# A change to a kernel

A Trainium2 kernel in raw Bass. Each change is traced through the code before it is run; then its result is given, and at the end why.

## The inputs

From the reference program:

~~~python
kernel_name = 'mk_vit_tower_cls_d1_tok_img512_r4_650008'
~~~

The reference program's inputs, by name, type and shape:

~~~text
x: float32 [64, 3, 224, 224]
cls_tok: float32 [1, 1, 128]
L0_tok_W_main: float32 [64, 768]
L0_tok_b_main: float32 [64]
L0_tok_W_sx: float32 [16, 768]
L0_tok_b_sx: float32 [16]
L0_tok_W_sy: float32 [16, 768]
L0_tok_b_sy: float32 [16]
L0_tok_ln_g: float32 [128]
L0_tok_ln_b: float32 [128]
L0_attn_w_qkv: float32 [384, 128]
L0_attn_w_proj: float32 [128, 128]
L0_attn_b_proj: float32 [128]
L0_ffn_router_w: float32 [64, 128]
L0_ffn_bias: float32 [64]
L0_ffn_shared_w_gate: float32 [2, 64, 128]
L0_ffn_shared_w_up: float32 [2, 64, 128]
L0_ffn_shared_w_down: float32 [2, 128, 64]
L0_ffn_w_gate: float32 [64, 64, 128]
L0_ffn_w_up: float32 [64, 64, 128]
L0_ffn_w_down: float32 [64, 128, 64]
~~~

## The kernel

This version passes the check below. Parts that the changes do not touch are left out, as marked.

~~~python
from contextlib import ExitStack
import concourse.bass as bass
from concourse import mybir
F32 = mybir.dt.float32
F32R = mybir.dt.float32r
BF16 = mybir.dt.bfloat16
ALU = mybir.AluOpType
ACT = mybir.ActivationFunctionType
AX_X = mybir.AxisListType.X
D = 128
HEADS, HD = 8, 16
PS, HP = 16, 8
GRID = 14
NTOK = 1 + GRID * GRID
PAIR = 2 * NTOK
COLS = PAIR + 2
T = 99
START = [0, T, NTOK, NTOK + T]
WIDTH = [T, NTOK - T, T, NTOK - T]
EXPERTS, TOPK, F = 64, 6, 64
ROUTED = EXPERTS // 2
UNITS = ROUTED + 1
EPS = 1e-5
GATE_EPS = 1e-9
LOWEST = -104.0
FILLER = -1e30
# ... lines 27 to 33 stand in the diff
    PAIRS = B // 2
    CAPACITY = float(max(1, int(B * NTOK * TOPK * 2.0 / EXPERTS)))
    with ExitStack() as ctx:
        def sb(name, shape, dt=F32):
            return ctx.enter_context(nc.sbuf_tensor(name, shape, dt))
        def sem(name):
            return ctx.enter_context(nc.semaphore(name))
        def sems(name, n):
            return [sem(f"{name}{i}") for i in range(n)]
        gate_ps = ctx.enter_context(nc.psum_tensor("gate_ps", [128, 512], F32))
        up_ps = ctx.enter_context(nc.psum_tensor("up_ps", [128, 512], F32))
        share_ps = ctx.enter_context(nc.psum_tensor("share_ps", [128, 512], F32))
        y_ps = ctx.enter_context(nc.psum_tensor("y_ps", [128, 512], F32))
        A = ctx.enter_context(nc.psum_tensor("A", [128, 4, 512], F32))
        SCORES = A[0:T, 0:2, 0:PAIR].rearrange("p a (h k) -> p a h k", h=2)
        conv_sb = sb("conv_sb", [96, HP, 128])
        conv_bias = sb("conv_bias", [128, 1])
        mask_sb = sb("mask_sb", [128, 2])
        perm_sb = sb("perm_sb", [128, 128])
        id_sb = sb("id_sb", [128, 128])
# ... lines 54 to 57 left out
        brout_sb = sb("brout_sb", [T, EXPERTS])
# ... lines 59 to 61 left out
        wr_sb = sb("wr_sb", [128, EXPERTS])
        before_sb = sb("before_sb", [T, 2, T], BF16)
        half_neg = sb("half_neg", [T, 4])
        gate_hi = sb("gate_hi", [128, UNITS, 128], F32R)
        gate_lo = sb("gate_lo", [128, UNITS, 128], F32R)
        up_hi = sb("up_hi", [128, UNITS, 128], F32R)
        up_lo = sb("up_lo", [128, UNITS, 128], F32R)
        down_sb = sb("down_sb", [128, UNITS, 128])
        stage = down_sb[:].rearrange("p u m -> p (u m)")
        select_sb = sb("select_sb", [128, ROUTED, 128], F32R)
        image = sb("image", [96, 2 * GRID, GRID * PS])
        raw = sb("raw", [128, COLS])
        pad_y = sb("pad_y", [128, 2, 16, 16])
        pad_x = sb("pad_x", [128, 2, 16, 16])
# ... lines 76 to 80 left out
        xn = sb("xn", [T, 4, 128])
        xT1 = sb("xT1", [128, COLS])
        q_sb = sb("q_sb", [128, 2, COLS])
        k_sb = sb("k_sb", [128, 2, 4, PAIR])
        v_sb = sb("v_sb", [T, 4, HEADS, 32])
        negmax = sb("negmax", [T, 8, 4])
        sums = sb("sums", [T, 4, HEADS])
        rinv = sb("rinv", [T, 4, HEADS])
        out_sb = sb("out_sb", [T, 4, 128])
        rwide = [xn, out_sb]
        prob = sb("prob", [T, 4, NTOK + 1])
        probT = sb("probT", [T, 2, 2, 4, T])
        heads = sb("heads", [128, 2, COLS])
# ... lines 94 to 96 left out
        xT2 = sb("xT2", [128, COLS])
        logit = sb("logit", [T, 4, EXPERTS])
        lmax = sb("lmax", [T, 4])
        shifted = sb("shifted", [T, 4, EXPERTS + 2])
        marked = sb("marked", [T, 4, EXPERTS + 2])
        top8 = sb("top8", [T, 4, 8])
        topr = sb("topr", [T, 4, 8])
        chosen = sb("chosen", [T, 4, EXPERTS], BF16)
        expl = sb("expl", [T, 4, EXPERTS])
        expc = expl
        zsum = sb("zsum", [T, 3, 4])
        rden = sb("rden", [T, 4])
        slot = logit
        kept = marked[:, :, 0:EXPERTS]
        counts = sb("counts", [T, EXPERTS])
        share_tok = sb("share_tok", [T, 4, 128], F32R)
        share_sb = sb("share_sb", [128, PAIR], F32R)
        x_hi = sb("x_hi", [128, PAIR], F32R)
# ... lines 115 to 121 stand in the diff
        split_step = sem("split_step")
        presets = sem("presets")
        image_in = sem("image_in")
        conv_done = sem("conv_done")
        conv_read = sem("conv_read")
        raw_step = sem("raw_step")
        raw_ready = sem("raw_ready")
        raw_t = sem("raw_t")
        bn_done = sems("bn_done", 3)
        var_ready = sems("var_ready", 3)
        eps_added = sems("eps_added", 3)
        rstd_ready = sems("rstd_ready", 3)
        z_ready = sem("z_ready")
# ... lines 135 to 141 left out
        qk_done = sems("qk_done", 4)
        qk_ready = sems("qk_ready", 4)
        v_done = sem("v_done")
        v_ready = sem("v_ready")
# ... lines 146 to 148 left out
        pt_done = [sems("pt_done_a", 8), sems("pt_done_b", 8)]
        pt_ready = [sems("pt_ready_a", 8), sems("pt_ready_b", 8)]
        pv_done = sems("pv_done", 8)
        pv_read = sems("pv_read", 8)
# ... lines 153 to 158 left out
        xn2_ready = sem("xn2_ready")
        xn2_t = sem("xn2_t")
        xT2_ready = sem("xT2_ready")
# ... lines 162 to 172 left out
        x_hi_ready = sem("x_hi_ready")
        x_lo_ready = sem("x_lo_ready")
        resid_copied = sem("resid_copied")
        gate_done = sem("gate_done")
        up_done = sem("up_done")
        share_done = sem("share_done")
        tanh_done = sem("tanh_done")
        silu_done = sem("silu_done")
        gated_done = sem("gated_done")
        hidden_done = sem("hidden_done")
        y_done = sem("y_done")
        y_read = sem("y_read")
        y_t = sem("y_t")
        out_added = sem("out_added")
        out_stored = sem("out_stored")
        out_free = sem("out_free")
        NCONST = 17
        x_view = x.rearrange("(p b) c (t y) x -> p c y b t x", b=2, y=PS)
        out_view = out.rearrange("(p b) t d -> p t b d", b=2)
        IMAGE = 12 * 16
        STORED = 2 * 16
        def combo(c):
            return c // 4, c // 2 % 2, c % 2
# ... lines 196 to 208 stand in the diff
            for dst, src in ((conv_sb[:], conv_w.rearrange("p (a b) -> p a b", a=HP)),
                             (conv_bias[:], conv_b), (mask_sb[:], masks), (perm_sb[:], perm),
                             (id_sb[:], ident), (cls_sb[:], cls_tok),
                             (wqk_sb[:], w_qk.rearrange("p (a b) -> p a b", a=4)), (wv_sb[:], w_v),
                             (wp_sb[:], w_p.rearrange("p (a b) -> p a b", a=2)), (wr_sb[:], w_r),
                             (before_f, before.rearrange("p (a b) -> p a b", a=2))):
                sp.dma_start(dst, src).then_inc(consts_in, 16)
            def load_image(p):
                for g in range(2):
                    w = GRID * PS - HP * g
                    for c in range(3):
                        for b in range(2):
                            sp.dma_start(image[48 * g + 16 * c:48 * g + 16 * c + 16, GRID * b:GRID * (b + 1), 0:w],
                                         x_view[p, c, :, b, :, HP * g:HP * g + w]).then_inc(image_in, 16)
            load_image(0)
            for dst, src in ((lng_sb, ln_g), (lnb_sb, ln_b), (bproj_sb, b_proj), (brout_sb, b_r)):
                sp.dma_start(dst[:], src).then_inc(consts_in, 16)
# ... lines 226 to 229 left out
            sp.dma_start(stage[:, 0:ROUTED * 128], select).then_inc(stage_in, 16)
            sp.wait_ge(split_step, 5)
            sp.dma_start(stage, w_down).then_inc(weights_in, 16)
            sp.wait_ge(conv_done, 1)
            load_image(1)
            def store(p):
                sp.wait_ge(out_added, p + 1 + CREDITS_Y)
                for half in range(2):
                    w = WIDTH[half]
                    sp.dma_start(out_view[p, T * half:T * half + w],
                                 out_sb[0:w].rearrange("t (b h) d -> t h b d", h=2)[:, half]
# ... lines 241 to 243 left out
            with sp.Fori(0, PAIRS - 2) as p:
                sp.wait_ge(conv_done, p + 2)
                load_image(p + 2)
                store(p)
            store(PAIRS - 2)
            store(PAIRS - 1)
        @block.tensor
        def _(pe):
            mm, tr = nc.tensor.matmul, nc.tensor.transpose
            ident_t = id_sb[0:T, 0:T]
            def conv(lo, hi):
                for px in range(lo, hi):
                    last = mm(A[:, 0, 0:2 * GRID * GRID].rearrange("p (t x) -> p t x", x=GRID),
                              conv_sb[:, px, :],
                              image[:].rearrange("p t (x q) -> p t x q", q=PS)[:, :, :, px],
                              start=(px == 0), stop=(px == HP - 1))
                return last
            def tokens_to_features(dst, src):
                for j in range(4):
                    w = WIDTH[j]
                    last = tr(dst[:, START[j]:START[j] + w], src[0:w, j, :], id_sb[0:w, 0:w])
                return last
            def scores(c):
                b, g, half = combo(c)
                j = 2 * b + half
                for r in range(4):
                    last = mm(SCORES[:, r // 2, r % 2], q_sb[:, g, START[j]:START[j] + T],
                              k_sb[:, g, r, NTOK * b:NTOK * (b + 1)], start=True, stop=True)
                last.then_inc(scores_done[c], 1)
            def transpose_probs(c, kt):
                for r in range(4):
                    last = tr(A[0:T, 2, T * r:T * (r + 1)], prob[:, r, T * kt:T * kt + T], ident_t)
                last.then_inc(pt_done[kt][c], 1)
            def weigh_values(c):
                b, g, half = combo(c)
                for r in range(4):
                    for kt in range(2):
                        w = WIDTH[kt]
                        last = mm(A[32 * r:32 * r + 32, 3, 0:T],
# ... lines 283 to 302 stand in the diff
                        pe.wait_ge(xT1_ready, v)
                    for n in (2 * (u - 7), 2 * (u - 7) + 1):
                        mm(A[:, (3 + n) % 4, 0:PAIR], wqk_sb[:, n, :], xT1[:, 0:PAIR],
                           start=True, stop=True).then_inc(qk_done[n], 1)
                if u == 9:
                    pe.wait_ge(qk_ready[0], v)
                    for j in range(4):
                        last = mm(A[0:T, 3, 128 * j:128 * j + 128], xT1[:, START[j]:START[j] + T], wv_sb[:],
                                  start=True, stop=True)
                    last.then_inc(v_done, 1)
                if 11 <= u < 19:
                    c = u - 11
                    pe.wait_ge(exp_done[c], v)
                    if c:
                        pe.wait_ge(pt_ready[1][c - 1], v)
                    transpose_probs(c, 0)
                if 10 <= u < 18:
                    if u == 10:
                        for n in range(4):
# ... lines 322 to 359 stand in the diff
                            kind = 0 if i == j else 1
                            last = mm(A[0:T, 2, EXPERTS * j:EXPERTS * (j + 1)], before_sb[0:WIDTH[i], kind, :],
                                      chosen[0:WIDTH[i], i, :], start=(i == 0), stop=(i == min(j, 3)))
                    last.then_inc(rank_done, 1)
                if u == 31:
                    pe.wait_ge(share_tok_ready, v)
                    tokens_to_features(A[:, 3, :], share_tok[:].bitcast(F32)).then_inc(share_t, 1)
            def expert_in(i, n1, v):
                if i == 0:
                    pe.wait_ge(x_lo_ready, v)
                pe.wait_ge(silu_done, n1)
                for w, xs, s, e in ((gate_hi, x_lo, True, False), (gate_lo, x_hi, False, False),
                                    (gate_hi, x_hi, False, True)):
                    last = mm(gate_ps[:, 0:PAIR], w[:, i, :], xs[:], start=s, stop=e)
                last.then_inc(gate_done, 1)
                pe.wait_ge(gated_done, n1)
                for w, xs, s, e in ((up_hi, x_lo, True, False), (up_lo, x_hi, False, False),
                                    (up_hi, x_hi, False, True)):
                    last = mm(up_ps[:, 0:PAIR], w[:, i, :], xs[:], start=s, stop=e)
                last.then_inc(up_done, 1)
                if i == 0:
                    pe.wait_ge(share_sb_ready, v)
                pe.wait_ge(hidden_done, n1)
                if i < ROUTED:
                    mm(share_ps[:, 0:PAIR], select_sb[:, i, :], share_sb[:], start=True, stop=True
                       ).then_inc(share_done, 1)
                else:
                    pe.nop().then_inc(share_done, 1)
            def expert_out(i):
                last = mm(y_ps[:, 0:PAIR], down_sb[:, i, :], hidden[:, i % 3, :],
                          start=(i == 0), stop=(i == UNITS - 1))
                if i == UNITS - 1:
                    last.then_inc(y_done, 1)
            def experts_and_attention(v, base, v_next, pixels):
# ... lines 394 to 400 stand in the diff
                pe.wait_ge(hidden_done, base + (UNITS + 1))
# ... lines 402 to 443 stand in the diff
                    act.wait_ge(max_ready[c], v)
                    if c:
                        act.wait_ge(pt_done[1][c - 1], v)
                    for r in range(4):
                        last = go(prob[:, r, 0:NTOK], SCORES[:, r // 2, r % 2], ACT.Exp,
# ... lines 449 to 460 stand in the diff
            def hand_over(v, units):
                act.wait_ge(up_done, units)
                act.wait_ge(xT2_ready, v)
                go(x_hi[:], xT2[:, 0:PAIR], ACT.Copy).then_inc(x_hi_ready, 1)
                act.wait_ge(share_t, v)
                go(share_sb[:], A[:, 3, 0:PAIR], ACT.Copy).then_inc(share_sb_ready, 1)
            def read_y(v):
                act.wait_ge(y_done, v)
                go(y_sb[:, 0:PAIR], y_ps[:, 0:PAIR], ACT.Copy).then_inc(y_read, 1)
# ... lines 470 to 485 stand in the diff
        @block.vector
        def _(dve):
            V = nc.vector
            def statistics(k, src, v):
                for j in range(4):
                    last = V.bn_stats(bn[:, k, j, :], src[:, j, :])
                last.then_inc(bn_done[k], 1)
                hold(dve, bn_done[k], v)
                for j in range(4):
                    last = V.bn_aggr(mv[:, k, j, :], bn[:, k, j, :])
                last.then_inc(var_ready[k], 1)
            def normalise(k, dst, src, v):
                dve.wait_ge(rstd_ready[k], v)
                for j in range(4):
                    last = V.tensor_scalar(dst[:, j, :], src[:, j, :], mv[:, k, j, 0:1], rstd[:, k, j:j + 1],
# ... lines 501 to 537 stand in the diff
                    j = 2 * b + half
# ... lines 539 to 552 stand in the diff
                        for j in range(4):
# ... lines 554 to 578 stand in the diff
                    V.tensor_reduce(lmax[:], logit[:], AX_X, ALU.max).then_inc(route_step, 1)
                    dve.wait_ge(route_step, route + 2)
                    V.tensor_tensor(logit[:], logit[:], lmax[:].unsqueeze(2).to_broadcast([T, 4, EXPERTS]),
                                    ALU.subtract).then_inc(route_step, 1)
# ... lines 583 to 589 stand in the diff
                    last.then_inc(route_step, 1)
                    dve.wait_ge(route_step, route + 4)
                    V.tensor_copy(topr[:, :, 0:TOPK], top8[:, :, 0:TOPK]).then_inc(route_step, 1)
                    hold(dve, route_step, route + 5)
# ... lines 594 to 608 stand in the diff
                    V.scalar_tensor_tensor(zsum[:, 2, :], zsum[:, 0, :], GATE_EPS, zsum[:, 1, :], ALU.mult, ALU.add
                                           ).then_inc(route_step, 1)
                    dve.wait_ge(route_step, route + 10)
                    V.reciprocal(rden[:], zsum[:, 2, :]).then_inc(rden_ready, 1)
                if u == 29:
                    dve.wait_ge(rank_done, v)
                    V.tensor_tensor(slot[:], A[0:T, 2, 0:4 * EXPERTS].rearrange("p (j e) -> p j e", j=4),
                                    counts[:].unsqueeze(1).to_broadcast([T, 4, EXPERTS]), ALU.add
                                    ).then_inc(route_step, 1)
                    dve.wait_ge(route_step, route + 11)
                    V.tensor_tensor(counts[:], A[0:T, 2, 4 * EXPERTS:5 * EXPERTS], counts[:], ALU.add)
                    V.scalar_tensor_tensor(kept, slot[:], CAPACITY, expc[:], ALU.is_lt, ALU.mult
                                           ).then_inc(route_step, 1)
                    dve.wait_ge(route_step, route + 12)
                    dve.wait_ge(rden_ready, v)
                    V.tensor_tensor(slot[:], kept, rden[:].unsqueeze(2).to_broadcast([T, 4, EXPERTS]), ALU.mult
                                    ).then_inc(route_step, 1)
                if u == 30:
                    dve.wait_ge(route_step, route + 13)
                    V.tensor_copy(share_tok[:, :, 0:EXPERTS], slot[:]).then_inc(share_hi, 1)
                    dve.wait_ge(share_hi, v)
                    V.tensor_tensor(share_tok[:, :, EXPERTS:], slot[:], share_tok[:, :, 0:EXPERTS].bitcast(F32),
                                    ALU.subtract).then_inc(share_tok_ready, 1)
            def expert(i, n2):
                h = hidden[:, i % 3, :]
                dve.wait_ge(tanh_done, n2)
                V.scalar_tensor_tensor(h, tanh[:, i % 2, :], 1.0, gate_ps[:, 0:PAIR], ALU.add, ALU.mult
                                       ).then_inc(silu_done, 1)
# ... lines 637 to 650 stand in the diff
            V.memset(topr[:], FILLER)
            V.memset(shifted[:], FILLER)
            V.memset(half_neg[:], -0.5).then_inc(presets, 4)
            dve.sem_inc(silu_done, 1)
            dve.sem_inc(gated_done, 1)
            dve.sem_inc(hidden_done, 1)
            dve.sem_inc(gate_done, 1)
            dve.sem_inc(up_done, 1)
            dve.sem_inc(share_done, 1)
            dve.sem_inc(out_added, CREDITS_Y)
            dve.sem_inc(out_free, CREDITS_Y)
            dve.sem_inc(resid_copied, 1)
            dve.wait_ge(consts_in, 16 * 15)
            V.tensor_copy(before_sb[:], before_f).then_inc(presets, 1)
            dve.wait_ge(presets, 5)
            for n, (hi, lo) in enumerate(((gate_hi, gate_lo), (up_hi, up_lo))):
                flat = hi[:].rearrange("p u m -> p (u m)")
                dve.wait_ge(stage_in, 16 * (n + 1))
                V.tensor_copy(flat, stage).then_inc(split_step, 1)
                dve.wait_ge(split_step, 2 * n + 1)
                V.tensor_tensor(lo[:].rearrange("p u m -> p (u m)"), stage, flat.bitcast(F32), ALU.subtract
                                ).then_inc(split_step, 1)
            dve.wait_ge(stage_in, 48)
# ... lines 674 to 686 stand in the diff
        @block.gpsimd
        def _(pool):
            G = nc.gpsimd
            def root(k, v):
                hold(pool, var_ready[k], v)
# ... lines 692 to 712 stand in the diff
                    pool.wait_ge(scaled, v)
                    G.tensor_tensor(h0[:], xn[:], lnb_sb[:].unsqueeze(1).to_broadcast([T, 4, 128]), ALU.add).then_inc(shifted_h0, 1)
# ... lines 715 to 730 stand in the diff
                pool.wait_ge(h1_ready, v)
                hold(pool, out_added, v + 1)
# ... lines 733 to 749 stand in the diff
    from concourse.bass_utils import run_bass_kernel_spmd as run
    a = {k: np.asarray(v) for k, v in inputs.items()}
    f4 = np.float32
    P = PS
    main = a["L0_tok_W_main"].reshape(64, 3, P, 2, HP).transpose(3, 1, 2, 4, 0)
    sy = a["L0_tok_W_sy"].reshape(16, 3, P, 2, HP).transpose(3, 1, 2, 4, 0)
    sx = a["L0_tok_W_sx"].reshape(16, 3, P, 2, HP).transpose(3, 1, 2, 4, 0)
    conv = np.zeros((2, 3, P, HP, 128), f4)
    conv[..., 0:64] = main
    conv[:, :, HP:, :, 64:80] = sy[:, :, :HP]
    conv[1, ..., 80:96] = sx[0]
    conv[:, :, :HP, :, 96:112] = sy[:, :, HP:]
    conv[0, ..., 112:128] = sx[1]
# ... lines 763 to 771 left out
    qkv = a["L0_attn_w_qkv"].reshape(3, 2, 4, HD, D)
    w_qk = np.zeros((D, 2, 2, 4, 32), f4)
    w_qk[..., 0:HD] = qkv[0:2].transpose(4, 1, 0, 2, 3)
    w_p = np.zeros((2, 4, 32, D), f4)
    w_p[:, :, 0:HD, :] = a["L0_attn_w_proj"].T.reshape(2, 4, HD, D)
# ... lines 777 to 779 left out
    select = np.zeros((2, EXPERTS, EXPERTS, F), f4)
    select[:, np.arange(EXPERTS), np.arange(EXPERTS), :] = 0.5
    before = np.ones((T, 2, T), f4)
    before[:, 0, :] = np.triu(np.ones((T, T), f4), 1)
    arrays = {
        "x": a["x"], "conv_w": conv.reshape(96, HP * 128), "conv_b": conv_b, "masks": masks.reshape(128, 2),
# ... lines 786 to 790 left out
        "w_r": a["L0_ffn_router_w"].T, "b_r": np.broadcast_to(a["L0_ffn_bias"], (T, EXPERTS)),
        "w_gate": by_feature(a["L0_ffn_w_gate"], a["L0_ffn_shared_w_gate"]),
        "w_up": by_feature(a["L0_ffn_w_up"], a["L0_ffn_shared_w_up"]),
        "w_down": down.reshape(UNITS, 128, D).transpose(1, 0, 2).reshape(128, UNITS * D),
        "select": select.reshape(128, EXPERTS * F), "before": before.reshape(T, 2 * T),
    }
    arrays = {k: np.ascontiguousarray(v) for k, v in arrays.items()}
    nc = bacc.Bacc("TRN2", target_bir_lowering=False, num_devices=1)
    args = [nc.dram_tensor(f"in_{k}", v.shape, mybir.dt.from_np(v.dtype), kind="ExternalInput").ap()
            for k, v in arrays.items()]
    shape = (a["x"].shape[0], NTOK, D)
    args.append(nc.dram_tensor("out_0", shape, F32, kind="ExternalOutput").ap())
    vit_layer(nc, **dict(zip(list(arrays) + ["out"], args)))
    r = run(nc, [{f"in_{k}": v for k, v in arrays.items()}], core_ids=[0])
    return r.results[0]["out_0"]
~~~

## The check

Each version is built for the chip and then run in the instruction-level simulator with its race detector on. The run must end, and the outputs must be finite and agree with the reference within bounds. A version can fail by a data race, a semaphore race, a deadlock, NaN or inf, wrong values, a read of memory that it has not written, or a refusal by the build. The simulator fills memory that was never written with NaN and refuses most reads of bytes that still belong to an earlier tile.

## Change 1, to the kernel above

~~~diff
--- before.py
+++ after.py
@@ -27,7 +27,7 @@
 CHOSEN = 1.0
 CREDITS_Y = 2
 ROUTE_STEPS = 13
-SHARED_BY_POOL = []
+CONV_AT = {22: 1, 23: 2, 25: 1, 26: 2, 27: 1, 28: 1}
 def vit_layer(nc, x, conv_w, conv_b, masks, perm, ident, cls_tok, ln_g, ln_b, w_qk, w_v, w_p, b_proj,
               w_r, b_r, w_gate, w_up, w_down, select, before, out):
     B = x.shape[0]
@@ -115,7 +115,7 @@
         x_lo = sb("x_lo", [128, PAIR], F32R)
         tanh = sb("tanh", [128, 2, PAIR])
         hidden = sb("hidden", [128, 3, PAIR])
-        y_sb = raw
+        y_sb = heads[:, 0, :]
         consts_in = sem("consts_in")
         weights_in = sem("weights_in")
         stage_in = sem("stage_in")
@@ -196,13 +196,6 @@
         def hold(eng, sem_, value):
             eng.wait_ge(sem_, value)
             eng.nop(nofuse=True)
-        def weigh(V, eng, i, n2):
-            h = hidden[:, i % 3, :]
-            if i < ROUTED:
-                eng.wait_ge(share_done, n2)
-                V.tensor_tensor(h, h, share_ps[:, 0:PAIR], ALU.mult).then_inc(hidden_done, 1)
-            else:
-                V.tensor_scalar(h, h, 0.25, None, ALU.mult).then_inc(hidden_done, 1)
         block = ctx.enter_context(nc.Block())
         @block.sync
         def _(sp):
@@ -283,20 +276,23 @@
                                   v_sb[0:w, 2 * b + kt, 4 * g + r, :], probT[0:w, c % 2, kt, r, :],
                                   start=(kt == 0), stop=(kt == 1), tile_position=(0, 32 * r))
                 last.then_inc(pv_done[c], 1)
-            def attention(u, v, pixels):
-                if u == 0:
-                    pe.wait_ge(image_in, pixels)
-                    pe.wait_ge(out_added, v)
-                    conv(0, 4)
+            def conv_part(u, pixels):
+                if u in CONV_AT:
+                    lo = sum(n for at, n in CONV_AT.items() if at < u)
+                    if lo == 0:
+                        pe.wait_ge(image_in, pixels)
+                    last = conv(lo, lo + CONV_AT[u])
+                    if lo + CONV_AT[u] == HP:
+                        last.then_inc(conv_done, 1)
+            def attention(u, v):
                 if u == 1:
-                    conv(4, HP).then_inc(conv_done, 1)
-                if u == 3:
                     pe.wait_ge(raw_ready, v)
                     for j in range(4):
                         last = tr(A[0:T, 1, 128 * j:128 * j + 128], raw[:, START[j]:START[j] + T], perm_sb[:])
                     last.then_inc(raw_t, 1)
                 if u == 6:
                     pe.wait_ge(xn1_ready, v)
+                    pe.wait_ge(out_added, v)
                     tokens_to_features(A[:, 2, :], xn).then_inc(xn1_t, 1)
                 if u in (7, 8):
                     if u == 7:
@@ -322,38 +318,39 @@
                             pe.wait_ge(qk_ready[n], v)
                         pe.wait_ge(v_ready, v)
                     scores(u - 10)
-                if 12 <= u < 20:
-                    c = u - 12
-                    pe.wait_ge(pt_ready[1][c], v)
-                    if c:
-                        pe.wait_ge(pv_read[c - 1], v)
-                    weigh_values(c)
                 if 11 <= u < 19:
                     c = u - 11
                     pe.wait_ge(pt_ready[0][c], v)
                     transpose_probs(c, 1)
-                if u == 21:
+                if 12 <= u < 20:
+                    c = u - 12
+                    if c == 7:
+                        pe.wait_ge(pt_ready[1][c], v)
+                    if c:
+                        pe.wait_ge(pv_read[c - 1], v)
+                    weigh_values(c)
+                if u == 20:
                     pe.wait_ge(rwide_ready, v)
                     for g in range(2):
                         last = tokens_to_features(A[:, g, :], rwide[g])
                     last.then_inc(rwide_t, 1)
-                if u == 22:
+                if u == 21:
                     pe.wait_ge(heads_ready, v)
                     for j in range(4):
                         for g in range(2):
                             last = mm(A[0:T, 2, 128 * j:128 * j + 128], heads[:, g, START[j]:START[j] + T],
                                       wp_sb[:, g, :], start=(g == 0), stop=(g == 1))
                     last.then_inc(proj_done, 1)
+                if u == 24:
+                    pe.wait_ge(xn2_ready, v)
+                    tokens_to_features(A[:, 1, :], xn).then_inc(xn2_t, 1)
                 if u == 25:
-                    pe.wait_ge(xn2_ready, v)
-                    tokens_to_features(A[:, 0, :], xn).then_inc(xn2_t, 1)
-                if u == 26:
                     pe.wait_ge(xT2_ready, v)
                     for j in range(4):
-                        last = mm(A[0:T, 1, EXPERTS * j:EXPERTS * (j + 1)], xT2[:, START[j]:START[j] + T], wr_sb[:],
+                        last = mm(A[0:T, 3, EXPERTS * j:EXPERTS * (j + 1)], xT2[:, START[j]:START[j] + T], wr_sb[:],
                                   start=True, stop=True)
                     last.then_inc(logits_done, 1)
-                if u == 29:
+                if u == 28:
                     pe.wait_ge(chosen_ready, v)
                     for j in range(5):
                         for i in range(min(j, 3) + 1):
@@ -394,7 +391,9 @@
                 for i in range(UNITS):
                     expert_in(i, base + (i + 1), v)
                     if v_next is not None:
-                        attention(i, v_next, pixels)
+                        attention(i, v_next)
+                    if pixels is not None:
+                        conv_part(i, pixels)
                     if i >= 2:
                         expert_out(i - 2)
                 expert_out(UNITS - 2)
@@ -402,42 +401,58 @@
                 expert_out(UNITS - 1)
                 pe.wait_ge(y_read, v)
                 for j in range(4):
-                    last = tr(A[0:T, 0, 128 * j:128 * j + 128], y_sb[:, START[j]:START[j] + T], id_sb[:])
+                    last = tr(A[0:T, 2, 128 * j:128 * j + 128], y_sb[:, START[j]:START[j] + T], id_sb[:])
                 last.then_inc(y_t, 1)
             pe.wait_ge(consts_in, 16 * 15)
             pe.wait_ge(presets, 5)
+            pe.wait_ge(image_in, IMAGE)
+            conv(0, HP).then_inc(conv_done, 1)
             for u in range(UNITS):
-                attention(u, 1, IMAGE)
+                attention(u, 1)
+                conv_part(u, 2 * IMAGE)
             pe.wait_ge(weights_in, 16)
             pe.wait_ge(split_step, 5)
-            with pe.Fori(0, PAIRS - 1) as p:
-                experts_and_attention(pe.snap(p + 1), pe.snap(p * UNITS), pe.snap(p + 2), IMAGE * (p + 2))
+            with pe.Fori(0, PAIRS - 2) as p:
+                experts_and_attention(pe.snap(p + 1), pe.snap(p * UNITS), pe.snap(p + 2), IMAGE * (p + 3))
+            experts_and_attention(PAIRS - 1, (PAIRS - 2) * UNITS, PAIRS, None)
             experts_and_attention(PAIRS, (PAIRS - 1) * UNITS, None, None)
         @block.scalar
         def _(act):
             go = nc.scalar.activation
-            def attention(u, v):
-                if u == 1:
+            def patches(part, v):
+                bank = A[:, 0, 0:2 * GRID * GRID]
+                if part == 0:
                     act.wait_ge(conv_done, v)
-                    bank = A[:, 0, 0:2 * GRID * GRID]
-                    for m, pad in ((0, pad_y), (1, pad_x)):
-                        for to, of in ((64, 96), (96, 64)):
-                            go(pad[to:to + 32, :, 1:1 + GRID, 1:1 + GRID],
-                               bank[of:of + 32].rearrange("p (b t x) -> p b t x", b=2, x=GRID), ACT.Copy,
-                               scale=mask_sb[of:of + 32, m:m + 1])
+                if part < 2:
+                    pad = (pad_y, pad_x)[part]
+                    for to, of in ((64, 96), (96, 64)):
+                        go(pad[to:to + 32, :, 1:1 + GRID, 1:1 + GRID],
+                           bank[of:of + 32].rearrange("p (b t x) -> p b t x", b=2, x=GRID), ACT.Copy,
+                           scale=mask_sb[of:of + 32, part:part + 1])
+                else:
                     go(raw[:, 0:PAIR].rearrange("p (b n) -> p b n", b=2)[:, :, 1:NTOK],
                        bank.rearrange("p (b n) -> p b n", b=2), ACT.Identity, bias=conv_bias[:, 0:1]
                        ).then_inc(conv_read, 1)
+            def attention(u, v, v_conv):
                 if u == 6:
                     act.wait_ge(xn1_t, v)
                     go(xT1[:, 0:PAIR], A[:, 2, 0:PAIR], ACT.Copy).then_inc(xT1_ready, 1)
-                if u == 7:
-                    act.wait_ge(qk_done[0], v)
-                    go(q_sb[:, 0, 0:PAIR], A[:, 3, 0:PAIR], ACT.Copy, scale=HD ** -0.5).then_inc(qk_ready[0], 1)
-                    act.wait_ge(qk_done[1], v)
+                if u in (7, 8):
+                    n = 2 * (u - 7) + 1
+                    act.wait_ge(qk_done[n], v)
                     for r in range(4):
-                        last = go(k_sb[32 * r:32 * r + 32, 0, r, :], A[32 * r:32 * r + 32, 0, 0:PAIR], ACT.Copy)
-                    last.then_inc(qk_ready[1], 1)
+                        last = go(k_sb[32 * r:32 * r + 32, n // 2, r, :],
+                                  A[32 * r:32 * r + 32, (3 + n) % 4, 0:PAIR], ACT.Copy)
+                    last.then_inc(qk_ready[n], 1)
+                if u == 9:
+                    act.wait_ge(v_done, v)
+                    go(v_sb[:, :, :, 0:HD], A[0:T, 3, :].rearrange("p (j h d) -> p j h d", j=4, h=HEADS), ACT.Copy
+                       ).then_inc(v_ready, 1)
+                if 11 <= u < 19:
+                    c = u - 11
+                    act.wait_ge(pt_done[0][c], v)
+                    go(probT[:, c % 2, 0], A[0:T, 2, 0:4 * T].rearrange("p (r q) -> p r q", r=4), ACT.Copy
+                       ).then_inc(pt_ready[0][c], 1)
                 if 10 <= u < 18:
                     c = u - 10
                     b, g, half = combo(c)
@@ -449,12 +464,14 @@
                                   bias=negmax[:, c, r:r + 1],
                                   accum_out=sums[:, 2 * b + half, 4 * g + r:4 * g + r + 1])
                     last.then_inc(exp_done[c], 1)
-                if u == 25:
+                if u == 24:
                     act.wait_ge(xn2_t, v)
-                    go(xT2[:, 0:PAIR], A[:, 0, 0:PAIR], ACT.Copy).then_inc(xT2_ready, 1)
-                if u == 27:
+                    go(xT2[:, 0:PAIR], A[:, 1, 0:PAIR], ACT.Copy).then_inc(xT2_ready, 1)
+                if u == 26:
                     act.wait_ge(shifted_ready, v)
                     go(expl[:], shifted[:, :, 0:EXPERTS], ACT.Exp).then_inc(expl_ready, 1)
+                if 29 <= u < 32 and v_conv is not None:
+                    patches(u - 29, v_conv)
             def expert(i, n2):
                 act.wait_ge(gate_done, n2)
                 go(tanh[:, i % 2, :], gate_ps[:, 0:PAIR], ACT.Tanh, scale=0.5).then_inc(tanh_done, 1)
@@ -470,16 +487,20 @@
             act.wait_ge(consts_in, 16 * 15)
             act.wait_ge(presets, 5)
             act.sem_inc(tanh_done, 1)
+            for part in range(3):
+                patches(part, 1)
             for u in range(UNITS):
-                attention(u, 1)
+                attention(u, 1, 2)
             hand_over(1, 1)
-            with act.Fori(0, PAIRS - 1) as p:
-                base, v, v_next = act.snap(p * UNITS), act.snap(p + 1), act.snap(p + 2)
+            def experts_and_attention(base, v, v_next, v_conv):
                 for i in range(UNITS):
                     expert(i, base + (i + 2))
-                    attention(i, v_next)
+                    attention(i, v_next, v_conv)
                 hand_over(v_next, base + (UNITS + 1))
                 read_y(v)
+            with act.Fori(0, PAIRS - 2) as p:
+                experts_and_attention(act.snap(p * UNITS), act.snap(p + 1), act.snap(p + 2), act.snap(p + 3))
+            experts_and_attention((PAIRS - 2) * UNITS, PAIRS - 1, PAIRS, None)
             for i in range(UNITS):
                 expert(i, (PAIRS - 1) * UNITS + i + 2)
             read_y(PAIRS)
@@ -501,37 +522,32 @@
                                            ALU.subtract, ALU.mult)
                 return last
             def attention(u, v, route):
-                if u == 3:
+                tok = A[0:T, 1, :].rearrange("p (j d) -> p j d", j=4)
+                if u == 1:
                     dve.wait_ge(raw_t, v)
-                    tok = A[0:T, 1, :].rearrange("p (j d) -> p j d", j=4)
                     statistics(0, tok, v)
+                if u == 2:
                     normalise(0, xn, tok, v).then_inc(z_ready, 1)
-                if u == 5:
+                if u == 4:
                     dve.wait_ge(h0_ready, v)
                     statistics(1, h0, v)
+                if u == 5:
                     normalise(1, xn, h0, v).then_inc(xn1_ready, 1)
-                if u == 8:
-                    dve.wait_ge(qk_done[2], v)
-                    V.tensor_scalar(q_sb[:, 1, 0:PAIR], A[:, 1, 0:PAIR], HD ** -0.5, None, ALU.mult
-                                    ).then_inc(qk_ready[2], 1)
-                    dve.wait_ge(qk_done[3], v)
-                    for r in range(4):
-                        last = V.tensor_copy(k_sb[32 * r:32 * r + 32, 1, r, :], A[32 * r:32 * r + 32, 2, 0:PAIR])
-                    last.then_inc(qk_ready[3], 1)
-                if u == 9:
-                    dve.wait_ge(v_done, v)
-                    V.tensor_copy(v_sb[:, :, :, 0:HD], A[0:T, 3, :].rearrange("p (j h d) -> p j h d", j=4, h=HEADS)
-                                  ).then_inc(v_ready, 1)
-                if 11 <= u < 19:
-                    c = u - 11
-                    dve.wait_ge(pt_done[0][c], v)
-                    V.tensor_copy(probT[:, c % 2, 0], A[0:T, 2, 0:4 * T].rearrange("p (r q) -> p r q", r=4)
-                                  ).then_inc(pt_ready[0][c], 1)
+                if u in (7, 8):
+                    n = 2 * (u - 7)
+                    dve.wait_ge(qk_done[n], v)
+                    V.tensor_scalar(q_sb[:, n // 2, 0:PAIR], A[:, (3 + n) % 4, 0:PAIR], HD ** -0.5, None, ALU.mult
+                                    ).then_inc(qk_ready[n], 1)
                 if 10 <= u < 18:
                     c = u - 10
                     dve.wait_ge(scores_done[c], v)
                     V.tensor_reduce(negmax[:, c, :].rearrange("p (a h) -> p a h", a=2), SCORES, AX_X, ALU.max,
                                     negate=True).then_inc(max_ready[c], 1)
+                if 11 <= u < 19:
+                    c = u - 11
+                    dve.wait_ge(pt_done[1][c], v)
+                    V.tensor_copy(probT[:, c % 2, 1], A[0:T, 2, 0:4 * T].rearrange("p (r q) -> p r q", r=4)
+                                  ).then_inc(pt_ready[1][c], 1)
                 if 12 <= u < 20:
                     c = u - 12
                     b, g, half = combo(c)
@@ -539,14 +555,10 @@
                     dve.wait_ge(pv_done[c], v)
                     V.tensor_copy(heads[:, g, START[j]:START[j] + WIDTH[j]], A[:, 3, 0:WIDTH[j]]
                                   ).then_inc(pv_read[c], 1)
-                if 11 <= u < 19:
-                    c = u - 11
-                    dve.wait_ge(pt_done[1][c], v)
-                    V.tensor_copy(probT[:, c % 2, 1], A[0:T, 2, 0:4 * T].rearrange("p (r q) -> p r q", r=4)
-                                  ).then_inc(pt_ready[1][c], 1)
-                if u == 20:
+                if u == 18:
                     dve.wait_ge(exp_done[7], v)
                     V.reciprocal(rinv[:], sums[:]).then_inc(rinv_done, 1)
+                if u == 19:
                     dve.wait_ge(rinv_done, v)
                     dve.wait_ge(out_free, v)
                     for g in range(2):
@@ -554,25 +566,26 @@
                             last = V.tensor_copy(rwide[g][:, j, :].rearrange("p (r d) -> p r d", r=4),
                                                  rinv[:, j, 4 * g:4 * g + 4].unsqueeze(2).to_broadcast([T, 4, 32]))
                     last.then_inc(rwide_ready, 1)
-                if u == 21:
+                if u == 20:
                     dve.wait_ge(rwide_t, v)
                     dve.wait_ge(pv_read[7], v)
                     for g in range(2):
                         last = V.tensor_tensor(heads[:, g, 0:PAIR], heads[:, g, 0:PAIR], A[:, g, 0:PAIR], ALU.mult)
                     last.then_inc(heads_ready, 1)
-                if u == 22:
+                if u == 21:
                     dve.wait_ge(proj_done, v)
                     dve.wait_ge(h0_biased, v)
                     dve.wait_ge(resid_copied, v)
                     V.tensor_tensor(h1[:].rearrange("p j d -> p (j d)"), A[0:T, 2, :],
                                     h0[:].rearrange("p j d -> p (j d)"), ALU.add).then_inc(h1_ready, 1)
-                if u == 23:
+                if u == 22:
                     dve.wait_ge(h1_ready, v)
                     statistics(2, h1, v)
+                if u == 23:
                     normalise(2, xn, h1, v).then_inc(xn2_ready, 1)
-                if u == 26:
+                if u == 25:
                     dve.wait_ge(logits_done, v)
-                    V.tensor_tensor(logit[:], A[0:T, 1, 0:4 * EXPERTS].rearrange("p (j e) -> p j e", j=4),
+                    V.tensor_tensor(logit[:], A[0:T, 3, 0:4 * EXPERTS].rearrange("p (j e) -> p j e", j=4),
                                     brout_sb[:].unsqueeze(1).to_broadcast([T, 4, EXPERTS]),
                                     ALU.add).then_inc(route_step, 1)
                     dve.wait_ge(route_step, route + 1)
@@ -583,7 +596,7 @@
                     dve.wait_ge(route_step, route + 3)
                     V.tensor_scalar(shifted[:, :, 0:EXPERTS], logit[:], LOWEST, None, ALU.max
                                     ).then_inc(shifted_ready, 1)
-                if u == 27:
+                if u == 26:
                     hold(dve, shifted_ready, v)
                     for j in range(4):
                         last = V.max(top8[:, j, :], shifted[:, j, 0:EXPERTS])
@@ -594,15 +607,16 @@
                     for j in range(4):
                         last = V.match_replace(marked[:, j, :], topr[:, j, :], shifted[:, j, :], CHOSEN)
                     last.then_inc(route_step, 1)
+                if u == 27:
                     dve.wait_ge(route_step, route + 6)
                     V.tensor_scalar(chosen[:], marked[:, :, 0:EXPERTS], CHOSEN, None, ALU.is_equal
                                     ).then_inc(chosen_ready, 1)
-                if u == 28:
                     dve.wait_ge(expl_ready, v)
                     V.tensor_reduce(zsum[:, 0, :], expl[:], AX_X, ALU.add).then_inc(route_step, 1)
                     dve.wait_ge(route_step, route + 7)
                     V.scalar_tensor_tensor(expc[:], marked[:, :, 0:EXPERTS], CHOSEN, expl[:], ALU.is_equal, ALU.mult
                                            ).then_inc(route_step, 1)
+                if u == 28:
                     dve.wait_ge(route_step, route + 8)
                     V.tensor_reduce(zsum[:, 1, :], expc[:], AX_X, ALU.add).then_inc(route_step, 1)
                     dve.wait_ge(route_step, route + 9)
@@ -637,14 +651,17 @@
                 dve.wait_ge(silu_done, n2)
                 dve.wait_ge(up_done, n2)
                 V.tensor_tensor(h, h, up_ps[:, 0:PAIR], ALU.mult).then_inc(gated_done, 1)
-                if i not in SHARED_BY_POOL:
-                    dve.wait_ge(gated_done, n2)
-                    weigh(V, dve, i, n2)
+                dve.wait_ge(gated_done, n2)
+                if i < ROUTED:
+                    dve.wait_ge(share_done, n2)
+                    V.tensor_tensor(h, h, share_ps[:, 0:PAIR], ALU.mult).then_inc(hidden_done, 1)
+                else:
+                    V.tensor_scalar(h, h, 0.25, None, ALU.mult).then_inc(hidden_done, 1)
             def add_output(v):
                 dve.wait_ge(y_t, v)
                 dve.wait_ge(resid_copied, v + 1)
                 dve.wait_ge(out_free, v + 1)
-                V.tensor_tensor(out_sb[:].rearrange("p j d -> p (j d)"), A[0:T, 0, :],
+                V.tensor_tensor(out_sb[:].rearrange("p j d -> p (j d)"), A[0:T, 2, :],
                                 resid[:].rearrange("p j d -> p (j d)"), ALU.add).then_inc(out_added, 1)
             for t in (raw[:], pad_y[:], pad_x[:], xT1[:], q_sb[:], k_sb[:], v_sb[:], prob[:], heads[:], xT2[:], counts[:]):
                 V.memset(t, 0.0)
@@ -674,13 +691,15 @@
             V.tensor_copy(select_sb[:].rearrange("p u m -> p (u m)"), stage[:, 0:ROUTED * 128]).then_inc(split_step, 1)
             for u in range(UNITS):
                 attention(u, 1, 0)
-            with dve.Fori(0, PAIRS - 1) as p:
-                base, v, v_next = dve.snap(p * UNITS), dve.snap(p + 1), dve.snap(p + 2)
-                route = dve.snap(ROUTE_STEPS * (p + 1))
+            def experts_and_attention(base, v, v_next, route):
                 for i in range(UNITS):
                     expert(i, base + (i + 2))
                     attention(i, v_next, route)
                 add_output(v)
+            with dve.Fori(0, PAIRS - 2) as p:
+                experts_and_attention(dve.snap(p * UNITS), dve.snap(p + 1), dve.snap(p + 2),
+                                      dve.snap(ROUTE_STEPS * (p + 1)))
+            experts_and_attention((PAIRS - 2) * UNITS, PAIRS - 1, PAIRS, ROUTE_STEPS * (PAIRS - 1))
             for i in range(UNITS):
                 expert(i, (PAIRS - 1) * UNITS + i + 2)
             add_output(PAIRS)
@@ -692,21 +711,21 @@
                 G.tensor_scalar(var_eps[:, k, :], mv[:, k, :, 1], EPS, None, ALU.add).then_inc(eps_added[k], 1)
                 pool.wait_ge(eps_added[k], v)
                 G.tensor_tensor(rstd[:, k, :], var_eps[:, k, :], half_neg[:], ALU.pow).then_inc(rstd_ready[k], 1)
-            def attention(u, v):
+            def neighbours(v):
+                pool.wait_ge(conv_read, v)
+                for pad, sem_, places in ((pad_y, raw_step, ((64, 2, 1), (96, 0, 1))),
+                                          (pad_x, raw_ready, ((64, 1, 2), (96, 1, 0)))):
+                    for at, dy, dx in places:
+                        dst = raw[at:at + 32, 0:PAIR].rearrange("p (b n) -> p b n", b=2)[:, :, 1:NTOK].rearrange(
+                            "p b (t x) -> p b t x", x=GRID)
+                        last = G.tensor_tensor(dst, dst, pad[at:at + 32, :, dy:dy + GRID, dx:dx + GRID], ALU.add)
+                    last.then_inc(sem_, 1)
+                    if sem_ is raw_step:
+                        pool.wait_ge(raw_step, v)
+            def attention(u, v, v_conv):
                 if u == 1:
-                    pool.wait_ge(resid_copied, v)
-                    pool.wait_ge(conv_read, v)
-                    for pad, sem_, places in ((pad_y, raw_step, ((64, 2, 1), (96, 0, 1))),
-                                              (pad_x, raw_ready, ((64, 1, 2), (96, 1, 0)))):
-                        for at, dy, dx in places:
-                            dst = raw[at:at + 32, 0:PAIR].rearrange("p (b n) -> p b n", b=2)[:, :, 1:NTOK].rearrange(
-                                "p b (t x) -> p b t x", x=GRID)
-                            last = G.tensor_tensor(dst, dst, pad[at:at + 32, :, dy:dy + GRID, dx:dx + GRID], ALU.add)
-                        last.then_inc(sem_, 1)
-                        if sem_ is raw_step:
-                            pool.wait_ge(raw_step, v)
-                if u == 3:
                     root(0, v)
+                if u == 2:
                     pool.wait_ge(z_ready, v)
                     G.tensor_tensor(xn[:], xn[:], lng_sb[:].unsqueeze(1).to_broadcast([T, 4, 128]), ALU.mult
                                     ).then_inc(scaled, 1)
@@ -715,16 +734,16 @@
                     hold(pool, shifted_h0, v)
                     G.tensor_copy(h0[0:1, 2, :], cls_sb[:])
                     G.tensor_copy(h0[0:1, 0, :], cls_sb[:]).then_inc(h0_ready, 1)
+                if u == 4:
+                    root(1, v)
                 if u == 5:
-                    root(1, v)
                     pool.wait_ge(xn1_ready, v)
                     G.tensor_tensor(h0[:], h0[:], bproj_sb[:].unsqueeze(1).to_broadcast([T, 4, 128]), ALU.add).then_inc(h0_biased, 1)
-                if u == 23:
+                if u == 22:
                     root(2, v)
-            def expert(i, n2):
-                if i in SHARED_BY_POOL:
-                    pool.wait_ge(gated_done, n2)
-                    weigh(G, pool, i, n2)
+                if u == 31 and v_conv is not None:
+                    pool.wait_ge(rstd_ready[2], v)
+                    neighbours(v_conv)
             def hand_over(v):
                 pool.wait_ge(x_hi_ready, v)
                 G.tensor_tensor(x_lo[:], xT2[:, 0:PAIR], x_hi[:].bitcast(F32), ALU.subtract).then_inc(x_lo_ready, 1)
@@ -733,17 +752,18 @@
                 G.tensor_copy(resid[:], h1[:]).then_inc(resid_copied, 1)
             pool.wait_ge(consts_in, 16 * 15)
             pool.wait_ge(presets, 5)
+            neighbours(1)
             for u in range(UNITS):
-                attention(u, 1)
+                attention(u, 1, 2)
             hand_over(1)
-            with pool.Fori(0, PAIRS - 1) as p:
-                base, v_next = pool.snap(p * UNITS), pool.snap(p + 2)
+            with pool.Fori(0, PAIRS - 2) as p:
+                v_next, v_conv = pool.snap(p + 2), pool.snap(p + 3)
                 for i in range(UNITS):
-                    expert(i, base + (i + 2))
-                    attention(i, v_next)
+                    attention(i, v_next, v_conv)
                 hand_over(v_next)
             for i in range(UNITS):
-                expert(i, (PAIRS - 1) * UNITS + i + 2)
+                attention(i, PAIRS, None)
+            hand_over(PAIRS)
 def kernel(**inputs):
     import numpy as np
     import concourse.bacc as bacc
~~~

### Trace

1. Hunks in order.
- `CONV_AT` replaces `SHARED_BY_POOL`; its counts sum to 8 = HP.
- `y_sb` moves from `raw` to `heads[:, 0, :]`.
- `weigh` is inlined on DVE.
- PE: conv for pair v+1 is spread over u = 22..28 into bank A0; the raw transposes move to u=1; the `out_added` wait moves to u=6; `weigh_values` comes after `transpose_probs(c, 1)`; xn2 goes to A1, logits to A3, y transposes to A2; one trip is peeled off.
- ACT: `patches` at u = 29..31; ACT takes both k copies, the v copy and the probT kt=0 copy.
- DVE: takes both q scalings; stages move earlier; `add_output` reads A2.
- Pool: `neighbours` at u=31; the `resid_copied` wait is dropped; a final attention and `hand_over(PAIRS)` are added.

2. Trip counts. PE runs conv 1 and conv 2 in the prologue, and loop trip p runs conv p+3, up to PAIRS at p = PAIRS-3. SP loads image 1 after `conv_done` ≥ 1 and image p+2 after `conv_done` ≥ p+2. Conv p+3 needs `IMAGE * (p + 3)`, supplied by that load. SP trip p then blocks in `store(p)` on `out_added` ≥ p+3, which is `add_output(p+1)` at the end of compute trip p. The next load therefore arrives for u=22 of trip p+1, and there is no cycle. Every engine runs attention for v = 1..PAIRS, so the counts match.

3. Bank A0, conv v+1 at u=22. Could an earlier reader still be active? The last reader is DVE at u=20 (`heads * A[:, g]`, then `heads_ready`), and PE u=21 waits on `heads_ready`. The write of the next pair into A0 is qk n=1 at u=7, (3+1)%4 = 0. It must follow the `patches` reads. The chain is `conv_read`, `neighbours`, `raw_ready`, then PE u=1, which precedes u=7. `conv_read` rides on the last ACT instruction, and the PSUM page of the Trainium skill states that ScalarE's queue is strict FIFO. Between u=22 and u=28 the other matmuls go to A1, A2, A3 and the expert banks, so no `start=True` clears the bits of A0. The accumulation holds.

4. `raw` and the pads. `patches(2, v+1)` writes `raw`, read by PE at u=1 (`raw_t` v). ACT waits on `conv_done` v+1, incremented by a PE matmul after DVE consumed `raw_t`, which orders it. The pads were read by `neighbours(v)`; `raw_ready` v reaches PE u=1 and then `conv_done` v+1. Column 0 of each image in `raw` keeps its memset zero, and those tokens are replaced by `cls_sb`.

5. `y_sb = heads[:, 0, :]`. `read_y(v)` writes it after `hand_over(v_next)`. The last reader is the projection at u=21, on PE before the matmul that increments `y_done`; PE also passed `chosen_ready`, downstream of `proj_done`. The last DVE writer precedes `heads_ready`. The y transposes read `START[3]:START[3]+T` = 296:395, so column 394 comes from the memset of `heads`, which is initialised. The next writer is the DVE copy at u=12, after `add_output` waited on `y_t`. This alias is safe.

6. Bank A2 at the end of a trip. The rank matmuls at u=28 write A2, whose previous reader is the h1 add at u=21, ordered through `xn2_ready`. DVE reads the ranks at u=29: `slot`, then `counts` with no increment of its own. The y transposes follow `share_tok_ready` (PE u=31) and `hidden_done` ≥ base+34, both incremented by later DVE instructions. The next A2 write is u=6, behind `pe.wait_ge(out_added, v)`.

7. The value of that `out_added` wait needs checking. `out_added` starts at `CREDITS_Y` = 2. In trip p, attention runs with v = p+2, and the add that must finish is `add_output(p)` from trip p-1, which brings the count to 2+p. The wait is ≥ p+2, which matches. The same u=6 also waits on `xn1_ready`, issued by DVE after that add.

8. Bank A1. Xn2 at u=24 overwrites A1 after `heads_ready`. ACT reads it and increments `xT2_ready`, which PE waits on at u=25, before the next u=1 writes A1. DVE reads `tok` at u=1 and u=2; qk n=2 writes A1 at u=8, after `xn1_ready`, which is downstream of `z_ready`. Nothing is open here.

9. Bank A3. Logits at u=25 follow `pv_read[7]`, through `heads_ready`. The share transposes at u=31 follow `share_tok_ready`. Qk n=0 at u=7 follows `share_sb_ready` in `expert_in(0)`. In the prologue-to-loop step the same wait applies. The v matmuls at u=9 wait on `qk_ready[0]`, now a DVE increment. `weigh_values(0)` follows `v_ready` at u=10.

10. The reordered probability path, run for c = u-11.
- PE u=11: waits `exp_done[0]`, transposes (0,0), scores(1), waits `pt_ready[0][0]`, transposes (0,1).
- PE u=12: waits `pt_ready[1][0]`, transposes (1,0), scores(2), transposes (1,1), `weigh_values(0)`. The needed `pt_ready[1][0]` was taken at the top of u=12, and `pt_ready[0][0]` at u=11.
- u=19: no transposes, so the explicit `if c == 7` wait on `pt_ready[1][7]` covers it.
- Slot reuse in probT: ACT writes slot c%2 after `pt_done[0][c]` at u = c+11, and `weigh_values(c-2)` ran at u = c+10. The Trainium skill's TensorE page states that matmuls end in program order, so that read is finished. The DVE kt=1 copy is later still.
- A2 readers alternate: ACT, then PE after `pt_ready[0][c]`, then DVE, then PE after `pt_ready[1][c]`.
- `prob`: exp(c+1) waits `pt_done[1][c]`; on ACT the copy of (c,0) is issued before it, so PE can reach that transpose.

11. Could the interleaving with experts deadlock? PE's `expert_in(i)` needs DVE's expert(i-1), which follows DVE attention(i-2). DVE at u=12 needs `pv_done[0]` from PE u=12, which needs ACT's u=12 copy, which needs only `gate_done` for i=12 and `pt_done[0][1]`. ACT u=26 needs `shifted_ready` from DVE u=25; DVE expert(26) needs from ACT only the tanh issued before it. PE u=28 needs DVE u=27, which follows expert(27), whose inputs PE issued earlier. DVE u=2 needs Pool `root(0)`. PE u=1 needs `neighbours`, finished in the previous trip before Pool's `hand_over`. No cycle appears.

12. SBUF moves. The `rwide` write at u=19 into `xn` follows `exp_done[7]`, downstream of `xn1_t`, and waits `out_free`. Pool writes `h0` at u=2 after `z_ready`; the previous DVE read at u=21 precedes it. The dropped `resid_copied` wait guarded `raw` as `y_sb`, which no longer applies; `h1` keeps its DVE wait. `mv[:, 0]` is rewritten after earlier Pool reads ordered by `rstd_ready`. `hand_over(PAIRS)` waits `out_added` ≥ PAIRS+1, given by `add_output(PAIRS-1-... )` counts: 2+(PAIRS-1) is reached at `add_output(PAIRS-1)`, which needs `resid_copied` ≥ PAIRS.

13. That last count must be resolved. `resid_copied` starts at 1 and `hand_over(k)` raises it to k+1. `add_output(v)` waits for v+1, so `hand_over(v)`. `hand_over(v)` holds for `out_added` ≥ v+1, so `add_output(v-1)`. For v = PAIRS this is `add_output(PAIRS-1)`, needing only `hand_over(PAIRS-1)`. It is consistent. The `out_free` increments are left out and are not judged.

14. Legality. The new ACT copies read PSUM and write fp32 SBUF on matching partitions; no space is added.

15. Forecast. No fault was found. The riskiest new accesses are the y transposes into A2, closed by `share_tok_ready`, `hidden_done` and the u=6 `out_added` wait, and the `heads` alias, closed by `y_done` and `y_t`. The version is expected to pass.

Verdict before the run: it passes the check (chance of passing: 77 in 100).

### Result

The version failed with a data race.

~~~text
RaceCondition: Serialization hazard (Pool instruction with Q7 core 0 reading SBUF partitions 64-79 then Pool instruction with Q7 core 4 reading SBUF partitions 64-79): the earlier instruction is Pool instruction #23 and engine Pool is only synchronized with Pool instructions through #22 when the current instruction issues; two Q7 cores both reading, or both writing, the same 16 SBUF partitions at the same time can corrupt data and hang the Pool engine (seen on trn2 hardware). Make the Pool engine wait for the earlier instruction's completion before it issues the current one.
Earlier instruction:
I-4274 :  PL TensorTensor wait:S[raw_step]>=2 out=[dt.float32@raw_set+25345:[[396, 32], [197, 2], [1, 196]]] in=[dt.float32@raw_set+25345:[[396, 32], [197, 2], [1, 196]], dt.float32@pad_x_set+32786:[[512, 32], [256, 2], [16, 14], [1, 14]]] op=AluOpType.add 
Current instruction:
I-4277 :  PL TensorTensor wait:S[x_hi_ready]>=1 out=[dt.float32r@x_lo_set:[[394, 128], [1, 394]]] in=[dt.float32@xT2_set:[[396, 128], [1, 394]], dt.float32@x_hi_set:[[394, 128], [1, 394]]] op=AluOpType.subtract  update:S[x_lo_ready]++1
~~~

## Trying a fix

Pool #23, I-4274, is the first `pad_x` add of `neighbours(2)` at prologue u=31. Its offset 25345 is 64 * 396 + 1, so its operand starts at partition 64 and core 0 serves partitions 64-79. The current instruction, I-4277, is the `x_lo` subtraction in `hand_over(1)`. It starts at partition 0, so core 4 serves those partitions.

Pool has waited only for `raw_step`, hence "through #22". The last `pad_x` add increments `raw_ready`, but Pool never waits on it, and `x_hi_ready` does not order these adds. Moving `neighbours` to `if u == 31 and v_conv is not None:` put it directly before `hand_over`.

Pool must wait for `raw_ready` before that subtraction. Placing the wait inside `neighbours` covers the prologue, the loop and the `neighbours(1)` call alike. The wait on `rstd_ready[2]` already guards entry at u=31.

~~~diff
--- before.py
+++ after.py
@@ -721,6 +721,5 @@
                         last = G.tensor_tensor(dst, dst, pad[at:at + 32, :, dy:dy + GRID, dx:dx + GRID], ALU.add)
                     last.then_inc(sem_, 1)
-                    if sem_ is raw_step:
-                        pool.wait_ge(raw_step, v)
+                    pool.wait_ge(sem_, v)
             def attention(u, v, v_conv):
                 if u == 1:
~~~

Pool now waits for `raw_ready` to reach v after the second pass. That increment sits on the last add, just as the `raw_step` wait already covered both `pad_y` adds. No count changes, and the next increment comes from Pool after the wait, so neither a deadlock nor a semaphore race is expected. The remaining risk is a fault in the loop trips, which the first run never reached, or in a left-out line. Chance of passing: 85 in 100.

The patched version passed the check.

The pass confirms that Pool's missing wait on its own last `pad_x` add was the fault. The patch cures it with a real ordering, though it was not run on a chip. After `neighbours(1)` the wait is redundant, since `var_ready[0]` already descends from `raw_ready`. A wait after `neighbours(v_conv)` at u = 31 would be the narrower place; no run tested it.

## Why change 1 failed

The deciding rule comes from the message: two Q7 cores must not read the same 16 partitions at once, even in different tensors. The Trainium skill's "GPSIMD Engine Reference" states that consecutive Pool instructions are no barrier between cores. In the passing kernel `root(0, v)` came next, and its `var_ready[0]` wait descends from `raw_ready` through `raw_t`. The message reports corruption and hangs on trn2.

The trace in hindsight. No step listed the neighbours of the moved block on the Pool queue. Step 11 came closest: "PE u=1 needs `neighbours`, finished in the previous trip before Pool's `hand_over`." That is false. The adds are issued before `hand_over`, and no Pool wait before the `x_lo` subtract confirms that they finished. Step 4 followed `raw_ready` towards PE and did not look at the next instruction on the Pool queue.

The printed code showed the gap. The new line `pool.wait_ge(rstd_ready[2], v)` makes Pool wait for its own 99-partition instruction before the 32-partition adds, and step 1 did not list it. The exit of `neighbours` had no matching wait, and its successor changed from `hold(pool, var_ready[k], v)` to `pool.wait_ge(x_hi_ready, v)`.

Step 12 contains a garbled name, `add_output(PAIRS-1-... )`, which step 13 resolves correctly as `add_output(PAIRS-1)`. Step 12 is also wrong that the dropped `resid_copied` wait guarded `raw` as `y_sb`. After the initial credit that semaphore is incremented by Pool's own `G.tensor_copy(resid[:], h1[:])`, so the wait held Pool for its own 99-partition copy before the 32-partition adds, and `raw` was already ordered through `conv_done` and `conv_read`. The counts in steps 2, 7 and 13 hold on a recount.

To carry over. When Pool instructions are moved or a wait between them is dropped, compare their start partitions with those of the Pool instructions before and after them. Where different start partitions make two cores both read, or both write, the same 16 partitions, Pool must take a wait that descends from the earlier one's completion, or an explicit drain, before it issues the later one, even if they touch different tensors. A wait that held only through another engine's chain at the old place does not move with the block.
